# A change to a kernel

A Trainium2 kernel in raw Bass. Each change is traced through the code before it is run; then its result is given, and at the end why.

## The inputs

From the reference program:

~~~python
kernel_name = 'mk_hybrid_d1_jaxref_r8_9d45ff'
~~~

The reference program's inputs, by name, type and shape:

~~~text
L0_attn_a_x: float32 [8, 256, 128]
L0_attn_a_norm_scale: float32 [128]
L0_attn_a_in_w: float32 [128, 512]
L0_attn_a_in_b: float32 [512]
L0_attn_a_conv_w: float32 [4, 256]
L0_attn_a_conv_b: float32 [256]
L0_attn_a_xproj_w: float32 [256, 96]
L0_attn_a_dt_w: float32 [64, 256]
L0_attn_a_dt_b: float32 [256]
L0_attn_a_A_log: float32 [256, 16]
L0_attn_a_D: float32 [256]
L0_attn_a_out_w: float32 [256, 128]
L0_attn_a_out_b: float32 [128]
L0_attn_b_W_uv: float32 [128, 640]
L0_attn_b_b_uv: float32 [640]
L0_attn_b_gamma: float32 [2, 128]
L0_attn_b_beta: float32 [2, 128]
L0_attn_b_W_out: float32 [256, 128]
L0_attn_b_b_out: float32 [128]
L0_ffn_router_w: float32 [128, 8]
L0_ffn_w_gate: float32 [8, 128, 352]
L0_ffn_w_up: float32 [8, 128, 352]
L0_ffn_w_down: float32 [8, 352, 128]
~~~

## The kernel

This version passes the check below. Parts that the changes do not touch are left out, as marked.

~~~python
from contextlib import ExitStack
import concourse.bass as bass
from concourse import mybir
ALU = mybir.AluOpType
ACT = mybir.ActivationFunctionType
AX = mybir.AxisListType
F32 = mybir.dt.float32
F32R = mybir.dt.float32r
I32 = mybir.dt.int32
U32 = mybir.dt.uint32
P = 128
H = 128
T = 256
S = 8
NC = T // P
IT = 2
NS = 16
KC = 4
PAD = KC - 1
RK = 64
XP = 128
# ... lines 22 to 29 left out
NP = RP + NE
FILLS = 2 * NP + NE
NSUM = 2
NR0 = 3
NARROW = 1
ROWS = P
LOW = 32
HALF = 11 * P
COMB = NE * NC
NR = 4
NDA = 12
NST = 3
NCH = 3
CH = 4
EPS = 1e-5
# ... lines 45 to 56 stand in the diff
AT = {"second": 34.79, "norm": -4.82, "norm2": -0.41, "route": 0.77, "pair": 1.666, "down": 19.37, "expert": 1.526,
      "attend_norm": 0.93, "attend": 9.46, "attend_stretch": 1.443, "in": -145.26, "in_stretch": 1.709,
      "soft": -118.45, "early": -85.35, "early_step": 1.192, "late": -50.3, "late_step": 1.705, "scan": -77.19,
      "state": 4.201, "rows": 19.67, "dx": -5.39, "y0": -23.72, "m_out": -2.1, "m_gate": 3.1, "weights": -92.85}
PERIOD = 70.0
M_IN = {"m_stats": -1.8, "m_pow": -1.69, "m_nb": 0.04, "m_norm": 1.05, "m_turn": 1.91, "m_hi": 2.73, "m_lo": 3.18,
        "m_ph": 4.41, "m_pad": 5.67, "m_tap0": 6.43, "m_mul1": 5.59, "m_add1": 6.52, "m_mul2": 8.31, "m_add2": 8.69,
        "m_mul3": 8.7, "m_add3": 9, "m_h": 11.98, "m_xp": 13.65, "m_xe": 16.84, "bc_out": 21.18, "m_dt": 16.57, "m_bias": 6.0}
M_SOFT = {"m_abs": 7.44, "m_e": 9.01, "m_u": 9.7, "m_ln": 12.83, "m_v": 10.18, "m_pos": 12.47, "m_delta": 13.99}
M_GATE = {"m_pg": -2.62, "m_g": -1.21}
M_OUT = {"m_gate": 3.28, "m_out": 4.54, "m_res": 6.76}
NORM = {"n_stats": -0.39, "n_pow": 0.52, "n_nb": 2.24, "n_norm": 2.31, "n_turn": 3.82, "n_hi": 5.18, "n_lo": 4.61}
ROUTE = {"r_logits": -0.14, "r_top": 0.73, "r_index": 0.99, "r_th": 1.49, "r_w2": 1.94, "r_spread": 1.85,
         "r_weight": 2}
ATTEND = {"a_pb": -0.48, "a_b": -0.53, "a_qk": 0.98, "a_pu": 0.63, "a_u": 1.21, "a_sc": 1.77, "a_rl": 3.08,
          "a_sq": 3.73, "a_pv": 5.45, "a_v": 6.01, "a_av": 7.47, "a_ua": 9.31, "a_wo": 9.06, "a_x": 11.82, "a_bias": 5.0}
PAIR = {"gate": -0.06, "up": 1.07, "silu": 1.1, "inner": 2.04}
EXPERT = {"down": 0.81, "combine": 5.6}
EARLY = {"f1": [-2.9, -0.8, -0.1, 0.1], "f2": [1.8, 0.2, 0.3, 0.8, 0.8, 0.1, -1.0, -0.2],
         "scan": [0.6, -2.4, -1.9, -0.1], "state": [-0.065, 0.015, -0.017], "in": [-11.6, -1.1, -5.0, -0.2],
# ... lines 77 to 85 stand in the diff
         "m_lo": [0.1, -46.6, -0.3], "m_ph": [-4.4, -52.2, 1.3], "m_pad": [-0.2, -43.5, -0.8],
         "m_tap0": [0.8, -33.0, 0.1], "m_mul1": [0, -9.0, -0.0], "m_add1": [-6.5, -4.6, -1.5],
         "m_mul2": [-31.5, -2.77, -1.1], "m_add2": [-35.9, -3.0, -0.6], "m_mul3": [-3.1, 5.3, 0],
         "m_add3": [4.6, 8.8, 0], "m_h": [1.4, -0.1, 3.0], "m_xp": [-2.3, 8.7, 6.8], "m_xe": [-3.3, 7.2, -3.3],
         "bc_out": [-4.7, 4.8, -0.6], "m_dt": [5.5, 11.6, 3.3], "m_abs": [-4.7, -4.46, -12.3],
         "m_e": [0.1, -3.93, -5.4], "m_u": [0.5, -2.4, 1.7], "m_ln": [1.5, -5.2, 3.4], "m_v": [-7.1, 6.4, 1.4],
         "m_pos": [-1.5, 4.8, 0.5], "m_delta": [1.5, 9.2, -1.5], "m_gate": [0.2, 1.8, -1.1],
         "m_out": [0.1, 3.0, -0.3], "m_res": [-0.6, 0.1, 2.0], "m_dx": [-0.9, 2.9, 2.6], "m_y0": [5.8, 4.5, 7.8],
         "m_pg": [-65.8, 1.4, -2.3], "m_g": [37.4, -2.3, 0], "m_bias": [0, 0, 0]}
PACE = {
        "first": [-1.67, -3.17, -0.19, -1.68, -0.69, -0.75, -2.22, -0.11, -2.68, -3.12, -3.36, -4.47, -7.22, -6.73, -7.69, -10.14],
        "second": [0.18, 0.77, 0.96, -0.67, -0.43, 2.63, 1.52, 0.56, 1.46, 0.42, -0.22, 0.94, 0.2, -1.75, -2.32, 1.82],
        "third": [1.8, 0.2, 1.02, -0.62, -0.55, -0.5, -0.86, -0.36, -1.0, 3.38, 1.76, 1.27, -0.67, -0.75, -2.56, -2.6],
        "later": [0, 0.39, 2.32, 3.73, 1.82, 0.87, 2.31, 0.48, 0.47, -0.91, 0.48, 0.22, 0.63, -0.71, 0.51, -0.32]}
STATE = {"dbx": -2.07, "scan": -0.33, "mulC": 1.21, "sum": 4.35}
def start_of(s, which):
    last = s == S - 1
# ... lines 103 to 106 left out
QUEUE = sorted(((s, which) for s in range(S) for which in (1, 2)), key=lambda f: start_of(*f))
PLACE = {f: q for q, f in enumerate(QUEUE)}
def build_plan():
    plan = []
    def put(at, table, arg, stretch=1.0):
# ... lines 112 to 115 left out
    for q, (s, which) in enumerate(QUEUE):
# ... lines 117 to 121 left out
        for g in range(NE // GROUP):
            plan.append((at + AT["pair"] * (RP + g) + PAIR["inner"] + 0.2, "move", (q, g)))
        for e in range(NE):
            put(at + AT["down"] + AT["expert"] * e, EXPERT, (q, e))
        if which == 2:
            plan.append((at + AT["second"], "store", s))
    for s in range(S):
        f = PERIOD * s
        a = f + PERIOD if s < S - 1 else start_of(s - 1, 2)
# ... lines 131 to 134 left out
        scan = f + AT["scan"] + moved("scan", s)
        step = AT["state"] * (1 + moved("state", s))
        for n in range(NS):
# ... lines 138 to 143 left out
            plan.append((f + at, "decay", (s, n)))
            put(scan + step * n + PACE[("first", "second", "third", "later")[min(s, 3)]][n], STATE, (s, n))
        put(scan, {"m_dx": AT["dx"], "m_y0": AT["y0"]}, s)
        for c in range(NS // CH):
            plan.append((scan + step * (CH * c - 8) + AT["rows"], "rows", (s, c)))
        put(scan + step * NS + AT["m_out"], M_OUT, s)
        put(scan + AT["m_gate"], M_GATE, s)
    put(-PERIOD * 2 + AT["in"] - 60, {"setup": 0}, 0)
    put(AT["in"] + moved("in", 0), TAPS, 0)
    put(AT["in"] + moved("in", 0), WEIGHTS, 0)
    return [(name, arg) for _, name, arg in sorted(plan, key=lambda entry: entry[0])]
def norm_order(schedule):
    return {arg: l for l, arg in enumerate(arg for name, arg in schedule if name == "n_stats")}
# ... lines 157 to 162 left out
def build(nc, x, vecs, in_w, xproj_w, dt_w, out_w, gate_w, up_w, down_w, uv_w, wo_w, row_b, bias_rows, router_w, out):
    schedule = build_plan()
    norms = norm_order(schedule)
    with ExitStack() as ctx:
        def sb(name, shape, dt=F32):
            return ctx.enter_context(nc.sbuf_tensor(name, shape, dt))
# ... lines 169 to 172 left out
        bc = nc.dram_tensor("bc", (S, 2 * NS * T), F32).ap()
# ... lines 174 to 178 left out
        bias = sb("bias", [P, 2, H])
# ... lines 180 to 189 left out
        xpw = sb("xpw", [P, IT, XP])
        dtw = sb("dtw", [RK + 1, IT * P])
        outw = sb("outw", [P, IT, H])
# ... lines 193 to 203 left out
        X = sb("X", [P, S, NC, H])
# ... lines 205 to 216 left out
        gact = sb("gact", [P, IT, T])
        xe = sb("xe", [P, T])
        sp_e = sb("sp_e", [P, IT, T])
        sp_u = sb("sp_u", [P, IT, T])
        sp_p = sb("sp_p", [P, IT, T])
        delta = sb("delta", [P, IT, T])
        rows_ring = sb("rows_ring", [P, NCH * CH * 2 * T])
        rowsbc = rows_ring[:].rearrange("p (r n k t) -> p r n k t", r=NCH, n=CH, k=2)
        dA = sb("dA", [P, NDA, IT, T])
        st = sb("st", [P, NST, IT, T])
        yacc = sb("yacc", [P, 2, IT, T])
        n_bn = sb("n_bn", [P, NC, 6])
# ... lines 229 to 235 stand in the diff
        top8 = sb("top8", [P, NC, 8])
        idx8 = sb("idx8", [P, NC, 8], U32)
        half = sb("half", [P, NC])
        dth = sb("dth", [P, NC])
        w2 = sb("w2", [P, NC, 2])
        spread_w = sb("spread_w", [P, NC, 2, NE])
        wts = sb("wts", [P, 2, NC, NE])
        sg = sb("sg", [P, 2, 2, T])
        inner_ring = sb("inner_ring", [P, NP * 2 * T])
        inner = inner_ring[:].rearrange("p (r b t) -> p r b t", r=NP, b=2)
        moved_rows = sb("moved_rows", [REM, NE // GROUP, T])
        at_base, at_q, at_k = sb("at_base", [P, T]), sb("at_q", [P, T]), sb("at_k", [P, T])
        at_uv = sb("at_uv", [P, 4 * T])
        at_u = at_uv[:, 0:2 * T].rearrange("p (a t) -> p a t", a=2)
        at_v = at_uv[:, 2 * T:].rearrange("p (a t) -> p a t", a=2)
        at_s = sb("at_s", [P, 2, T])
# ... lines 252 to 258 stand in the diff
        def states_in(u, n):
            return two(rot[1]) if u == 0 and n % 2 else dbxps
        def v(col, n=1):
            return vec[:, col:col + n]
        def place(q, k):
            if q < NARROW:
                return NR0, q * FILLS + k
            return NR, (q - NARROW) * FILLS + k
        def bank_of(q, k):
            banks, i = place(q, k)
            return rot[NR - banks + i % banks]
        def emptied(q, k):
# ... lines 271 to 274 left out
            else:
                i -= banks
            q, k = first + i // FILLS, i % FILLS
            if k >= 2 * NP:
                return s["f_x"], COMB * q + NC * (k - 2 * NP + 1)
            return s["f_in" if k % 2 else "f_sg"], q * NP + k // 2 + 1
        def each(a):
            return a.unsqueeze(3).broadcast_to([P, NC, 2, NE])
        def run_schedule(share):
            for name, arg in schedule:
                if name in share:
                    share[name](arg)
# ... lines 287 to 313 stand in the diff
                    sp.dma_start(down[0:rows, :, k, :],
                                 down_w[:, k * P:k * P + rows, :].rearrange("e p h -> p e h")).then_inc(s["d_down"], 16)
            def bc_out(u):
                sp.wait_ge(s["m_xe"], u + 1)
                sp.dma_start(bc[u].rearrange("(r t) -> r t", t=T), xe[96:128, :]).then_inc(s["d_bc"], 16)
            def rows(arg):
                u, c = arg
                g = u * (NS // CH) + c
                if c == 0:
                    sp.wait_ge(s["d_bc"], 16 * (u + 1))
# ... lines 324 to 329 stand in the diff
                dst = rows_ring[:, (g % NCH) * CH * 2 * T:(g % NCH + 1) * CH * 2 * T]
                sp.dma_start(dst, src).then_inc(d_row[g % NCH], 16)
            def move(arg):
                q, g = arg
                if q:
                    sp.wait_ge(s["f_dn"], NE * (q - 1) + GROUP * (g + 1))
                for k in range(GROUP - 1):
                    r = g * (GROUP - 1) + k
                    if k == 0 or r % 2 == 0:
                        sp.wait_ge(s["f_in"], NP * q + r // 2 + 1)
                    sp.dma_start(moved_rows[32 * k:32 * (k + 1), g, :], inner[REM:P, r // 2, r % 2, :]).then_inc(s[f"d_mv{g}"], 16)
            def store(k):
# ... lines 342 to 349 stand in the diff
        def _(pool):
            def setup(_):
                nc.gpsimd.memset(ident[:], 0.0).then_inc(s["w_zero"], 1)
                pool.wait_ge(s["w_zero"], 1)
                nc.gpsimd.affine_select(out=ident[:], in_=ident[:], compare_op=ALU.not_equal, fill=1.0, base=0,
                                        pattern=[[-1, P]], channel_multiplier=1).then_inc(s["w_const"], 1)
                nc.gpsimd.memset(neghalf[:], -0.5).then_inc(s["w_zero"], 1)
                nc.gpsimd.memset(one_at[:], 0.0).then_inc(s["w_zero"], 1)
                nc.gpsimd.iota(iota_i[:], pattern=[[1, NE]], base=0, channel_multiplier=0).then_inc(s["w_iota"], 1)
                pool.wait_ge(s["w_zero"], 3)
                nc.gpsimd.affine_select(out=one_at[:], in_=one_at[:], compare_op=ALU.not_equal, fill=1.0, base=-RK,
                                        pattern=[[0, 1]], channel_multiplier=1).then_inc(s["w_msk"], 1)
# ... lines 362 to 364 left out
            def n_pow(arg):
                l = norms[arg]
                pool.wait_ge(s["n_var"], l + 1)
                if l:
                    pool.wait_ge(s["n_xm"], l)
                nc.gpsimd.tensor_tensor(n_r[:], n_ve[:, :, 0], neghalf[:], ALU.pow).then_inc(s["n_rstd"], 1)
            def m_bias(u):
                if u == 0:
                    pool.wait_ge(s["d_bias"], 16)
                pool.wait_ge(s["m_xm"], u + 1)
                nc.gpsimd.tensor_tensor(X[:, u], X[:, u], bias[:, 0:1, :].broadcast_to([P, NC, H]), ALU.add).then_inc(s["m_bs"], 1)
            def a_bias(a):
                pool.wait_ge(s["n_xm"], norms["a", a] + 1)
                nc.gpsimd.tensor_tensor(X[:, a], X[:, a], bias[:, 1:2, :].broadcast_to([P, NC, H]), ALU.add).then_inc(s["a_bs"], 1)
            def r_weight(q):
                pool.wait_ge(s["r_w2"], q + 1)
                pool.wait_ge(s["r_sp"], q + 1)
                nc.gpsimd.tensor_tensor(spread_w[:], spread_w[:], each(w2[:]), ALU.mult).then_inc(s["r_pw"], 1)
                pool.wait_ge(s["r_pw"], q + 1)
                if q > 1:
                    pool.wait_ge(s["f_x"], COMB * (q - 1))
                nc.gpsimd.tensor_tensor(wts[:, q % 2], spread_w[:, :, 0], spread_w[:, :, 1], ALU.add).then_inc(s["r_w"], 1)
            def conv_product(k):
                def product(u):
# ... lines 389 to 395 left out
                    nc.gpsimd.tensor_tensor(tap[:], xpad[:, :, k:k + T], w, ALU.mult).then_inc(s["m_tap"], 1)
# ... lines 397 to 406 left out
            def m_delta(u):
# ... lines 408 to 410 left out
                pool.wait_ge(s["m_ln"], u + 1)
# ... lines 412 to 414 left out
            def mulC(arg):
# ... lines 416 to 418 left out
                row = rowsbc[:, (i // CH) % NCH, n % CH, 1:2, :].broadcast_to([P, IT, T])
                nc.gpsimd.tensor_tensor(st[:, i % NST], st[:, i % NST], row, ALU.mult).then_inc(s["m_p"], 1)
            def sum_states(arg):
# ... lines 422 to 426 left out
                if n == 0:
                    pool.wait_ge(s["m_y0"], u + 1)
# ... lines 429 to 431 left out
            def m_gate(u):
# ... lines 433 to 436 left out
                nc.gpsimd.tensor_tensor(yacc[:, u % 2], yacc[:, u % 2], gact[:], ALU.mult).then_inc(s["m_yg"], 1)
            run_schedule({"setup": setup, "m_pow": m_pow, "n_pow": n_pow, "r_weight": r_weight, "m_bias": m_bias, "a_bias": a_bias, "m_mul1": conv_product(1), "m_add1": conv_sum(1),
                          "m_mul2": conv_product(2), "m_add2": conv_sum(2), "m_mul3": conv_product(3), "m_add3": conv_sum(3), "m_delta": m_delta, "mulC": mulC,
                          "sum": sum_states, "m_gate": m_gate})
        @block.scalar
        def _(act):
# ... lines 443 to 448 left out
            def setup(_):
                table("exp")
                act.wait_ge(s["d_vecs"], 16)
                nc.scalar.activation(A[:].rearrange("p a n -> p (a n)"), v(V_ALOG, IT * NS), ACT.Exp).then_inc(s["w_A"], 1)
            def split_in(_):
                act.wait_ge(s["d_inw"], 16)
                nc.scalar.copy(inw_hi[:], in_raw).then_inc(s["w_inhi"], 1)
            def split_rows(_):
                act.wait_ge(s["d_rowb"], 32)
                act.wait_ge(s["w_edge"], 1)
                nc.scalar.copy(rowb[0:1, :], rowb_raw[0:1, :])
                nc.scalar.copy(rowb[LOW:LOW + 1, :], rowb_raw[LOW:LOW + 1, :]).then_inc(s["w_bhi"], 1)
            def split_gate(k):
                def part(_):
                    act.wait_ge(s["d_gate"], 16)
                    half = slice(k * HALF, (k + 1) * HALF)
                    nc.scalar.copy(gate_hi[:, half], gate_raw[:, half]).then_inc(s["w_gh"], 1)
                return part
            def split_up(k):
                def part(_):
                    act.wait_ge(s["d_up"], 16)
                    half = slice(k * HALF, (k + 1) * HALF)
                    nc.scalar.copy(up_hi[:, half], up_raw[:, half]).then_inc(s["w_uh"], 1)
                return part
            def split_uv(_):
                act.wait_ge(s["d_rw"], 16)
                nc.scalar.copy(rw_hi, rw_raw[:]).then_inc(s["w_vh"], 1)
                act.wait_ge(s["d_uv"], 16)
                nc.scalar.copy(uv_hi[:], uv_raw).then_inc(s["w_vh"], 1)
            def m_norm(u):
# ... lines 479 to 481 left out
                for c in range(NC):
                    ins = nc.scalar.activation(m_xn[:, c, :], X[:, u, c, :], ACT.Identity, bias=m_b[:, c, 0:1],
                                               scale=m_r[:, c:c + 1])
                ins.then_inc(s["m_xm"], 1)
            def m_hi(u):
# ... lines 487 to 489 left out
                nc.scalar.activation(m_xhi[:], mamba(u)[:, 0:T], ACT.Copy, scale=v(V_NS)).then_inc(s["m_hi"], 1)
            def m_pad(u):
                act.wait_ge(s["m_ph"], u + 1)
                if u == 0:
                    act.wait_ge(s["w_edge"], 1)
                elif u == 1:
# ... lines 496 to 498 left out
                for it in range(IT):
                    ins = nc.scalar.activation(xpad[:, it, PAD:], two(mamba(u))[:, it], ACT.Identity, bias=v(V_INB + it))
                ins.then_inc(s["m_pad"], 1)
            def m_tap0(u):
# ... lines 503 to 505 left out
                for it in range(IT):
                    ins = nc.scalar.activation(conv[:, it], xpad[:, it, 0:T], ACT.Identity, bias=v(V_CB + it),
                                               scale=v(V_CW + it * KC))
                ins.then_inc(s["m_tap0"], 1)
            def m_h(u):
# ... lines 511 to 515 left out
                if u:
                    act.wait_ge(s["m_dx"], u)
                    act.wait_ge(s["m_y0"], u)
                    act.wait_ge(s["m_xp"], u)
                nc.scalar.activation(h[:], conv[:], ACT.Silu).then_inc(s["m_h"], 1)
            def m_g(u):
# ... lines 522 to 525 left out
                for it in range(IT):
                    ins = nc.scalar.activation(gact[:, it], two(mambaps if u else rot[3])[:, it], ACT.Silu, bias=v(V_INB + IT + it))
                ins.then_inc(s["m_g"], 1)
            def m_xe(u):
                act.wait_ge(s["m_xp"], u + 1)
# ... lines 531 to 535 left out
                nc.scalar.activation(xe[:], mamba(u)[:, 0:T], ACT.Identity, bias=one_at[:]).then_inc(s["m_xe"], 1)
# ... lines 537 to 542 left out
            def m_e(u):
                table("exp")
                act.wait_ge(s["m_abs"], u + 1)
                nc.scalar.activation(sp_e[:], sp_e[:], ACT.Exp, scale=-1.0).then_inc(s["m_e"], 1)
            def m_u(u):
                act.wait_ge(s["m_e"], u + 1)
                nc.scalar.activation(sp_u[:], sp_e[:], ACT.Copy, bias=1.0).then_inc(s["m_u"], 1)
            def m_ln(u):
                table("exp")
                act.wait_ge(s["m_u"], u + 1)
                act.wait_ge(s["m_v"], u + 1)
                nc.scalar.activation(sp_e[:], sp_u[:], ACT.Ln).then_inc(s["m_ln"], 1)
            def m_y0(u):
# ... lines 556 to 558 left out
                for it in range(IT):
                    ins = nc.scalar.activation(yacc[:, u % 2, it], h[:, it], ACT.Copy, scale=v(V_D + it))
                ins.then_inc(s["m_y0"], 1)
            def decay(arg):
                u, n = arg
                i = u * NS + n
                table("exp")
                act.wait_ge(s["m_delta"], u + 1)
                if i == 0:
                    act.wait_ge(s["w_A"], 2)
                    act.wait_ge(s["w_edge"], 1)
                if i >= NDA:
                    act.wait_ge(s["m_scan"], i - NDA + 1)
# ... lines 572 to 587 stand in the diff
                kind, k = arg
                act.wait_ge(s["n_xt"], l + 1)
                if kind == "q" and k >= 2:
                    act.wait_ge(s["f_U"], NP * (k - 1))
                    act.wait_ge(s["r_lg"], k - 1)
                elif kind == "a" and k:
                    act.wait_ge(s["a_pv"], k)
                nc.scalar.copy(xhi[k % 2 if kind == "q" else "A"][:], chainps[:, 0:T]).then_inc(s["n_hi"], 1)
            def r_th(q):
                table("silu")
                act.wait_ge(s["r_top"], NC * (q + 1))
                nc.scalar.activation(half[:], top8[:, :, 1], ACT.Copy, scale=-0.5).then_inc(s["r_half"], 1)
                act.wait_ge(s["r_half"], q + 1)
                for c in range(NC):
                    ins = nc.scalar.activation(dth[:, c:c + 1], top8[:, c, 0:1], ACT.Tanh, bias=half[:, c:c + 1], scale=0.5)
                ins.then_inc(s["r_th"], 1)
            def r_w2(q):
                act.wait_ge(s["r_th"], q + 1)
                if q:
                    act.wait_ge(s["r_w"], q)
                nc.scalar.activation(w2[:, :, 0], dth[:], ACT.Copy, bias=0.5, scale=0.5)
                nc.scalar.activation(w2[:, :, 1], dth[:], ACT.Copy, bias=0.5, scale=-0.5).then_inc(s["r_w2"], 1)
# ... lines 610 to 617 left out
            def a_b(a):
                table("silu")
                act.wait_ge(s["a_pb"], a + 1)
                nc.scalar.activation(at_base[:], chainps[:, 0:T], ACT.Silu, bias=v(V_UVB + 2)).then_inc(s["a_b"], 1)
            def a_qk(a):
# ... lines 623 to 627 left out
                nc.scalar.activation(at_q[:], at_base[:], ACT.Identity, bias=qvec[:, 1:2], scale=qvec[:, 0:1])
                nc.scalar.activation(at_k[:], at_base[:], ACT.Identity, bias=v(V_BETA + 1),
                                     scale=v(V_GAMMA + 1)).then_inc(s["a_qk"], 1)
            def a_u(a):
                table("silu")
                act.wait_ge(s["a_pu"], a + 1)
                if a:
                    act.wait_ge(s["a_wo"], a)
                for k in range(2):
                    ins = nc.scalar.activation(at_u[:, k], two(chainps)[:, k], ACT.Silu, bias=v(V_UVB + k))
                ins.then_inc(s["a_u"], 1)
            def a_v(a):
                table("silu")
                act.wait_ge(s["a_pv"], a + 1)
                if a:
                    act.wait_ge(s["a_av"], a)
                nc.scalar.activation(at_v[:], two(chainps), ACT.Silu).then_inc(s["a_v"], 1)
            def a_rl(a):
# ... lines 646 to 653 stand in the diff
                nc.scalar.activation(at_s[:], at_s[:], ACT.Square).then_inc(s["a_sq"], 1)
# ... lines 655 to 661 stand in the diff
        def _(dve):
            chain = [0]
            def mark(ins):
                chain[0] += 1
                ins.then_inc(s["v_chain"], 1)
                return chain[0]
            def link():
                dve.wait_ge(s["v_chain"], chain[0])
            def setup(_):
                mark(nc.vector.memset(ones_rows[:].bitcast(F32), 0.0))
                nc.vector.memset(zeros[:], 0.0).then_inc(s["w_zeros"], 1)
                nc.vector.memset(rowb[:].bitcast(F32), 0.0)
                link()
                for k in (0, LOW):
# ... lines 676 to 678 left out
            def split_in(_):
# ... lines 680 to 683 left out
                nc.vector.tensor_scalar(a, a, -1.0, None, ALU.mult).then_inc(s["w_A"], 1)
            def lo_rows(_):
                dve.wait_ge(s["w_bhi"], 1)
                nc.vector.tensor_tensor(rowb[LOW:LOW + 1, :], rowb_raw[LOW:LOW + 1, :],
                                        rowb[LOW:LOW + 1, :].bitcast(F32), ALU.subtract).then_inc(s["w_blo"], 1)
                dve.wait_ge(s["w_iota"], 1)
                nc.vector.tensor_copy(iota8[:], iota_i[:]).then_inc(s["w_io8"], 1)
                mark(nc.vector.tensor_scalar(qvec[:, 0:1], v(V_GAMMA), 1.0 / T, None, ALU.mult))
                nc.vector.tensor_scalar(qvec[:, 1:2], v(V_BETA), 1.0 / T, None, ALU.mult).then_inc(s["w_q"], 1)
            def split_gate(k):
                def part(_):
                    dve.wait_ge(s["w_gh"], k + 1)
                    half = slice(k * HALF, (k + 1) * HALF)
                    nc.vector.tensor_tensor(gate_lo[:, half], gate_raw[:, half], gate_hi[:, half].bitcast(F32),
                                            ALU.subtract).then_inc(s["w_gl"], 1)
                return part
            def split_up(k):
                def part(_):
                    dve.wait_ge(s["w_uh"], k + 1)
                    half = slice(k * HALF, (k + 1) * HALF)
                    nc.vector.tensor_tensor(up_lo[:, half], up_raw[:, half], up_hi[:, half].bitcast(F32),
                                            ALU.subtract).then_inc(s["w_ul"], 1)
                return part
            def split_uv(_):
                dve.wait_ge(s["w_vh"], 1)
                nc.vector.tensor_tensor(rw_lo, rw_raw[:], rw_hi.bitcast(F32), ALU.subtract).then_inc(s["w_vl"], 1)
                dve.wait_ge(s["w_vh"], 2)
                nc.vector.tensor_tensor(uv_lo[:], uv_raw, uv_hi[:].bitcast(F32), ALU.subtract).then_inc(s["w_vl"], 1)
            def pairs(column):
                return column.broadcast_to([P, NC, 2])
            def norm_stats(u, bn, mv):
                for c in range(NC):
                    mark(nc.vector.bn_stats(bn[:, c, :], X[:, u, c, :]))
                link()
                for c in range(NC):
                    mark(nc.vector.bn_aggr(mv[:, c, :], bn[:, c, :]))
                link()
            def m_stats(u):
# ... lines 722 to 729 stand in the diff
                                        ALU.mult, ALU.add).then_inc(s["m_var"], 1)
            def m_nb(u):
                dve.wait_ge(s["m_rstd"], u + 1)
                nc.vector.scalar_tensor_tensor(out=m_b[:], in0=pairs(m_mv[:, :, 0:1]), scalar=-1.0,
                                               in1=pairs(m_r[:].unsqueeze(2)), op0=ALU.mult, op1=ALU.mult).then_inc(s["m_nb"], 1)
            def m_lo(u):
                dve.wait_ge(s["m_hi"], u + 1)
                nc.vector.scalar_tensor_tensor(out=m_xlo[:], in0=mamba(u)[:, 0:T], scalar=v(V_NS),
                                               in1=m_xhi[:].bitcast(F32), op0=ALU.mult,
                                               op1=ALU.subtract).then_inc(s["m_lo"], 1)
            def m_conv(u):
                if u:
                    return
                dve.wait_ge(s["m_tap0"], 1)
                for k in range(1, KC):
                    for it in range(IT):
                        ins = nc.vector.scalar_tensor_tensor(out=conv[:, it], in0=xpad[:, it, k:k + T],
                                                             scalar=v(V_CW + it * KC + k), in1=conv[:, it],
                                                             op0=ALU.mult, op1=ALU.add)
# ... lines 749 to 753 left out
            def m_v(u):
                dve.wait_ge(s["m_e"], u + 1)
                nc.vector.scalar_tensor_tensor(out=two(mamba(u)), in0=two(mamba(u)), scalar=0.0, in1=sp_e[:], op0=ALU.max,
                                               op1=ALU.add).then_inc(s["m_v"], 1)
            def m_pos(u):
                dve.wait_ge(s["m_v"], u + 1)
                dve.wait_ge(s["m_u"], u + 1)
                nc.vector.scalar_tensor_tensor(out=sp_p[:], in0=sp_u[:], scalar=-1.0, in1=two(mamba(u)), op0=ALU.add,
                                               op1=ALU.subtract).then_inc(s["m_pos"], 1)
            def m_delta(u):
# ... lines 764 to 766 left out
                dve.wait_ge(s["m_ln"], 1)
                nc.vector.tensor_tensor(delta[:], sp_e[:], sp_p[:], ALU.subtract).then_inc(s["m_delta"], 1)
            def m_dx(u):
# ... lines 770 to 772 left out
                nc.vector.tensor_tensor(dxps, delta[:], h[:], ALU.mult).then_inc(s["m_dx"], 1)
            def dbx(arg):
# ... lines 775 to 778 left out
                dve.wait_ge(d_row[g % NCH], 16 * (g // NCH + 1))
                if u:
                    dve.wait_ge(s["m_scan"], i)
                elif n > 1:
                    dve.wait_ge(s["m_scan"], n - 1)
                row = rowsbc[:, g % NCH, n % CH, 0:1, :].broadcast_to([P, IT, T])
                nc.vector.tensor_tensor(states_in(u, n), dxps, row, ALU.mult).then_inc(s["m_dbx"], 1)
            def scan(arg):
# ... lines 787 to 797 left out
                nc.vector.tensor_tensor_scan(out=st[:, i % NST].rearrange(flat), data0=dA[:, i % NDA].rearrange(flat),
                                             data1=states_in(u, n).rearrange(flat), initial=0.0, op0=ALU.mult,
                                             op1=ALU.add).then_inc(s["m_scan"], 1)
            def m_gate(u):
# ... lines 802 to 804 left out
                dve.wait_ge(s["m_g"], u + 1)
                nc.vector.tensor_tensor(yacc[:, u % 2], two(rot[0]), gact[:], ALU.mult).then_inc(s["m_yg"], 1)
            def m_res(u):
                dve.wait_ge(s["m_out"], u + 1)
                dve.wait_ge(s["m_bs"], u + 1)
                nc.vector.tensor_tensor(X[:, u], X[:, u], two(mambaps[:, 0:T]), ALU.add).then_inc(s["m_x1"], 1)
            def n_stats(arg):
                kind, k = arg
                u = k if kind == "a" else QUEUE[k][0]
                if kind == "a":
                    dve.wait_ge(s["f_x"], COMB * (PLACE[u, 1] + 1))
                elif QUEUE[k][1] == 1:
# ... lines 817 to 829 stand in the diff
                dve.wait_ge(s["n_hi"], norms[arg] + 1)
                nc.vector.tensor_tensor(xlo[key][:], chainps[:, 0:T], xhi[key][:].bitcast(F32),
                                        ALU.subtract).then_inc(s["n_lo"], 1)
            parts = chainps[:, T:T + 2 * NC * NE].rearrange("p (c k e) -> p c e k", c=NC, k=2)
            logit = chainps[:, T + 2 * NC * NE:T + 3 * NC * NE].rearrange("p (c e) -> p c e", c=NC)
            def logits(c):
                return logit[:, c]
            def r_top(q):
                dve.wait_ge(s["r_lg"], q + 1)
                mark(nc.vector.tensor_reduce(logit, parts, AX.X, ALU.add))
                link()
                if q:
                    dve.wait_ge(s["r_th"], q)
                for c in range(NC):
                    nc.vector.max(top8[:, c, :], logits(c)).then_inc(s["r_top"], 1)
            def r_index(q):
                for c in range(NC):
                    dve.wait_ge(s["r_top"], NC * q + c + 1)
                    nc.vector.max_index(idx8[:, c, :], top8[:, c, :], logits(c)).then_inc(s["r_dd"], 1)
            def r_spread(q):
                dve.wait_ge(s["r_dd"], NC * (q + 1))
                if q == 0:
                    dve.wait_ge(s["w_io8"], 1)
                else:
                    dve.wait_ge(s["r_w"], q)
                expert = iota8[:].unsqueeze(1).unsqueeze(1).broadcast_to([P, NC, 2, NE])
                nc.vector.tensor_tensor(spread_w[:], expert, each(idx8[:, :, 0:2]), ALU.is_equal).then_inc(s["r_sp"], 1)
            def inner_step(arg):
# ... lines 858 to 863 left out
                nc.vector.tensor_tensor(inner[:, j], sg[:, k % 2], two(bank_of(q, 2 * j + 1)), ALU.mult).then_inc(s["f_in"], 1)
            def combine(arg):
                q, e = arg
                u, _ = QUEUE[q]
                dve.wait_ge(s["f_dn"], NE * q + e + 1)
                if e == 0:
                    dve.wait_ge(s["r_w"], q + 1)
                for c in range(NC):
                    i = COMB * q + NC * e + c
                    if e:
                        dve.wait_ge(s["f_x"], i - 1)
                    part = bank_of(q, 2 * NP + e)[:, c * H:(c + 1) * H]
                    nc.vector.scalar_tensor_tensor(out=X[:, u, c, :], in0=part, scalar=wts[:, q % 2, c, e:e + 1],
                                                   in1=X[:, u, c, :], op0=ALU.mult, op1=ALU.add).then_inc(s["f_x"], 1)
            def a_ua(a):
                dve.wait_ge(s["a_av"], a + 1)
                dve.wait_ge(s["a_u"], a + 1)
                nc.vector.tensor_tensor(at_u[:], at_u[:], two(chainps), ALU.mult).then_inc(s["a_ua"], 1)
            def a_x(a):
                dve.wait_ge(s["a_wo"], a + 1)
                dve.wait_ge(s["a_bs"], a + 1)
                nc.vector.tensor_tensor(X[:, a], X[:, a], two(chainps[:, 0:T]), ALU.add).then_inc(s["a_x"], 1)
# ... lines 886 to 892 stand in the diff
        def _(pe):
            reader = {"chain": None, "mamba": None, "second": None}
            def free(bank):
                if reader[bank]:
                    sem, value = reader[bank]
                    pe.wait_ge(s[sem], value)
            def transposes(bank, src):
                for c in range(NC):
                    ins = nc.tensor.transpose(bank[:, c * P:(c + 1) * P], src[:, c * P:(c + 1) * P], ident[:])
                return ins
            def three(bank, w, xv, start=True, stop=True):
                nc.tensor.matmul(bank, w[0], xv[0], start=start, stop=False)
# ... lines 905 to 908 left out
            def warm(bank, count):
                for _ in range(count):
                    nc.tensor.matmul(bank[:, 0:P], ident[:], ident[:], start=True, stop=True)
            def add_zeros(bank, count):
                for _ in range(count):
                    nc.tensor.matmul(bank[0:P // 2, 0:P], zeros[:], ident[:], start=False, stop=False)
            def m_turn(u):
                if u == 0:
                    pe.wait_ge(s["w_const"], 1)
                    warm(chainps, WARM["m_turn"])
# ... lines 919 to 922 left out
            def project(u, bank, first_tile, sem):
# ... lines 924 to 928 left out
                ins.then_inc(s[sem], 1)
            def m_ph(u):
                if u == 0:
                    warm(chainps, WARM["m_ph"])
                free(bank_name(u))
                project(u, mamba(u), 0, "m_ph")
# ... lines 935 to 944 left out
            def m_xp(u):
                if u == 0:
                    warm(chainps, WARM["m_xp"])
                    pe.wait_ge(s["d_xpw"], 16)
                free(bank_name(u))
                pe.wait_ge(s["m_h"], u + 1)
                for it in range(IT):
                    ins = nc.tensor.matmul(mamba(u)[:, 0:T], xpw[:, it, :], h[:, it], start=it == 0, stop=it == IT - 1)
                ins.then_inc(s["m_xp"], 1)
                reader[bank_name(u)] = ("m_xe", u + 1)
            def m_dt(u):
                if u == 0:
                    pe.wait_ge(s["d_dtw"], 16)
                free(bank_name(u))
                for it in range(IT):
                    ins = nc.tensor.matmul(two(mamba(u))[:, it], dtw[:, it * P:(it + 1) * P], xe[0:RK + 1, :],
# ... lines 961 to 963 left out
            def m_out(u):
                if u == 0:
                    pe.wait_ge(s["d_outw"], 16)
                free("mamba")
                pe.wait_ge(s["m_yg"], u + 1)
                for c in range(NC):
                    bank = mambaps[:, c * H:(c + 1) * H]
                    for it in range(IT):
                        ins = nc.tensor.matmul(bank, yacc[:, u % 2, it, c * P:(c + 1) * P], outw[:, it, :], start=it == 0,
                                               stop=it == IT - 1)
                ins.then_inc(s["m_out"], 1)
                if u < NSUM:
                    warm(rot[0] if u else chainps, WARM["out"])
                reader["mamba"] = ("m_x1", u + 1)
            def n_turn(arg):
                l = norms[arg]
                free("chain")
                pe.wait_ge(s["n_xm"], l + 1)
                transposes(chainps, n_xn[:].rearrange("p c h -> p (c h)")).then_inc(s["n_xt"], 1)
                reader["chain"] = ("n_lo", l + 1)
            def r_logits(q):
# ... lines 985 to 992 left out
                ins.then_inc(s["r_lg"], 1)
                reader["chain"] = ("r_dd", NC * (q + 1))
            def sum_states(arg):
# ... lines 996 to 1001 left out
                if n == 0:
                    pe.wait_ge(s["w_zeros"], 1)
                    pe.wait_ge(s["m_y0"], u + 1)
                    nc.tensor.matmul(two(rot[0]), ident[:], yacc[:, u % 2], start=True, stop=False)
                if n > NS // 2:
                    add_zeros(rot[0], WARM["sum"])
# ... lines 1008 to 1015 left out
            def gate(arg):
# ... lines 1017 to 1020 left out
                elif q == 0 and 2 * j < NR0:
                    pe.wait_ge(s["m_g"], 1)
                elif q == NARROW and j == 0:
                    pe.wait_ge(s["m_yg"], NSUM)
                else:
                    sem, value = emptied(q, 2 * j)
                    pe.wait_ge(sem, value)
                if j == 0:
                    pe.wait_ge(s["n_lo"], norms["q", q] + 1)
                products(bank_of(q, 2 * j), (gate_hi, gate_lo), q, j).then_inc(s["f_G"], 1)
            def up(arg):
# ... lines 1032 to 1035 left out
                else:
                    sem, value = emptied(q, 2 * j + 1)
                    pe.wait_ge(sem, value)
                products(bank_of(q, 2 * j + 1), (up_hi, up_lo), q, j).then_inc(s["f_U"], 1)
            def lower(arg):
                q, e = arg
                if q == 0 and e == 0:
                    pe.wait_ge(s["d_down"], 16 * NB)
                sem, value = emptied(q, 2 * NP + e)
                pe.wait_ge(sem, value)
# ... lines 1046 to 1049 left out
                for c in range(NC):
                    for n, (pair, half, rows) in enumerate(down_tiles(e)):
                        cols = slice(c * P, (c + 1) * P)
                        act_in = moved_rows[0:rows, half, cols] if pair is None else inner[0:rows, pair, half, cols]
                        ins = nc.tensor.matmul(bank_of(q, 2 * NP + e)[:, c * H:(c + 1) * H], act_in, down[0:rows, e, n, :],
# ... lines 1055 to 1072 left out
            def a_pv(a):
                free("chain")
                if a == 0:
                    pe.wait_ge(s["w_blo"], 1)
# ... lines 1077 to 1090 left out
            def a_av(a):
                free("chain")
                pe.wait_ge(s["a_sq"], a + 1)
                for k in range(2):
                    for c in range(NC):
                        ins = nc.tensor.matmul(two(chainps)[:, k], at_v[:, c, k * P:(k + 1) * P], at_s[:, c],
# ... lines 1097 to 1099 left out
            def a_wo(a):
                free("chain")
                if a == 0:
                    pe.wait_ge(s["d_wo"], 16)
# ... lines 1104 to 1109 left out
            run_schedule({"m_turn": m_turn, "m_ph": m_ph, "m_pg": m_pg, "m_xp": m_xp, "m_dt": m_dt, "sum": sum_states, "m_out": m_out,
                          "n_turn": n_turn, "r_logits": r_logits, "gate": gate, "up": up, "down": lower, "a_pb": a_pb,
                          "a_pu": a_pu, "a_pv": a_pv, "a_sc": a_sc, "a_av": a_av, "a_wo": a_wo})
def kernel(**inputs):
# ... lines 1114 to 1128 left out
    xproj = w[a + "xproj_w"].reshape(IT, P, RK + 2 * NS)
    xproj_w = np.zeros((P, IT, XP), np.float32)
    xproj_w[:, :, 0:RK] = xproj[:, :, 0:RK].transpose(1, 0, 2)
    xproj_w[:, :, 96:128:2] = xproj[:, :, RK:RK + NS].transpose(1, 0, 2)
    xproj_w[:, :, 97:128:2] = xproj[:, :, RK + NS:].transpose(1, 0, 2)
    def tiles(weights):
        w3 = weights.transpose(1, 0, 2)
        parts = [w3[:, e, 0:2 * P] for e in range(NE)]
        for g in range(0, NE, GROUP):
            for k in range(GROUP - 1):
                parts += [w3[:, g + k, 2 * P:], w3[:, g + GROUP - 1, 2 * P + 32 * k:2 * P + 32 * (k + 1)]]
        return np.concatenate(parts, axis=1)
    row_b = np.tile(uv_b[2 * P:4 * P], 2).reshape(1, -1)
    bias_rows = np.concatenate([w[a + "out_b"], w[b + "b_out"]]).reshape(1, -1)
    laid = {
# ... lines 1144 to 1146 left out
        "xproj_w": xproj_w,
        "dt_w": np.concatenate([w[a + "dt_w"], w[a + "dt_b"].reshape(1, -1)], axis=0),
        "out_w": w[a + "out_w"].reshape(IT, P, H).transpose(1, 0, 2),
        "gate_w": tiles(w[f + "w_gate"]),
        "up_w": tiles(w[f + "w_up"]),
# ... lines 1152 to 1155 left out
        "bias_rows": bias_rows,
# ... lines 1157 to 1167 left out
~~~

## The check

Each version is built for the chip and then run in the instruction-level simulator with its race detector on. The run must end, and the outputs must be finite and agree with the reference within bounds. A version can fail by a data race, a semaphore race, a deadlock, NaN or inf, wrong values, a read of memory that it has not written, or a refusal by the build. The simulator fills memory that was never written with NaN and refuses most reads of bytes that still belong to an earlier tile.

## Change 1, to the kernel above

~~~diff
--- before.py
+++ after.py
@@ -45,12 +45,12 @@
 RMS_EPS = 1e-6
 V_NS, V_INB, V_CW, V_CB, V_ALOG, V_D, V_UVB, V_GAMMA, V_BETA, V_END = 0, 1, 5, 13, 15, 47, 49, 52, 54, 56
 SEMS = """
- d_mv0 d_mv1 d_vecs d_x0 d_x1 d_xs d_inw d_xpw d_dtw d_outw d_rowb d_bias d_gate d_up d_down d_uv d_wo d_rw
+ d_mv0 d_mv1 d_vecs d_x0 d_xs d_inw d_xpw d_dtw d_outw d_rowb d_bias d_gate d_up d_down d_uv d_wo d_rw
  d_bc d_r0 d_r1 d_r2 d_out
  w_zero w_zeros w_const w_iota w_io8 w_msk w_edge w_A w_inhi w_inlo w_q w_bhi w_blo w_gh w_gl w_uh w_ul w_vh w_vl v_chain
  m_var m_rstd m_nb m_xm m_xt m_hi m_lo m_ph m_pad m_tap0 m_tap m_sum m_conv0 m_h m_xp m_xe m_dt m_abs m_e m_u m_ln m_v m_pos m_delta m_dx m_y0
  m_pg m_g m_dA m_dbx m_scan m_p m_ysum m_yacc m_yg m_out m_bs m_x1
- n_var n_rstd n_nb n_xm n_xt n_hi n_lo r_lg r_top r_dd r_half r_th r_sp r_pw r_w2 r_w
+ n_var n_rstd n_neg n_xc n_xm n_xt n_hi n_lo r_lg r_top r_dd r_half r_th r_sp r_pw r_w2 r_w
  f_G f_U f_sg f_in f_dn f_x
  a_pb a_b a_qk a_pu a_u a_pv a_v a_sc a_rl a_sq a_av a_ua a_wo a_bs a_x
 """.split()
@@ -77,9 +77,9 @@
          "soft": [-6.6, 7.8, 2.8, 2.0], "early": [-9.8, -6.6, -5.6, 0.6], "late": [-19.2, 7.0, 2.3, 0.9],
          "attend": [1.6, -2.0, -0.8, -2.4, -1.6, -1.5, -0.8, 1.5]}
 TAPS = {"split_in": -14.04, "lo_in": 2.72, "split_rows": 43.71, "lo_rows": 46.83, "h_table": 3.55}
-WARM = {"m_turn": 8, "m_ph": 2, "m_xp": 22, "sum": 2, "out": 6}
+WARM = {"m_turn": 8, "m_ph": 2, "m_xp": 16, "sum": 2, "out": 6}
 WEIGHTS = {"split_gate0": 17.8, "split_gate1": 17.85, "lo_gate0": 19.81, "lo_gate1": 22.15, "split_up0": 37.75,
-           "split_up1": 64.87, "split_uv": 75.62, "load_x": 80.0, "load_down": 90, "lo_up0": 143.91, "lo_up1": 148.91,
+           "split_up1": 64.87, "split_uv": 75.62, "load_down": 90, "lo_up0": 143.91, "lo_up1": 148.91,
            "lo_uv": 146.97}
 SHIFT = {"m_stats": [2.4, -68.2, -1.1], "m_pow": [-13.1, -63.5, -0.0], "m_nb": [2.0, -65.6, -0.1],
          "m_norm": [-11.5, -57.9, 1.4], "m_turn": [-28.1, -59.0, 1.3], "m_hi": [-1.5, -56.4, -0.0],
@@ -229,7 +229,7 @@
         n_mv = sb("n_mv", [P, NC, 2])
         n_ve = sb("n_ve", [P, NC, 2])
         n_r = sb("n_r", [P, NC])
-        n_b = sb("n_b", [P, NC, 2])
+        n_b = sb("n_b", [P, NC])
         n_xn = sb("n_xn", [P, NC, H])
         xhi = {k: sb(f"xhi_{k}", [P, T], F32R) for k in (0, 1, "A")}
         xlo = {k: sb(f"xlo_{k}", [P, T], F32R) for k in (0, 1, "A")}
@@ -252,7 +252,7 @@
         gate_raw, up_raw = inner_ring[:, 0:FW], inner_ring[:, FW:2 * FW]
         uv_raw = at_uv[:, 0:640]
         in_raw = rows_ring[:, 0:2 * IT * P]
-        rowb_raw = at_s[0:LOW + 1].rearrange("p a t -> p (a t)")
+        rowb_raw = rows_ring[0:LOW + 1, 4096:4096 + 4 * P]
         d_row = [s["d_r0"], s["d_r1"], s["d_r2"]]
         def mamba(u):
             return rot[2] if u == 1 else mambaps
@@ -287,27 +287,24 @@
         block = ctx.enter_context(nc.Block())
         @block.sync
         def _(sp):
-            def seq(k, n):
-                return x[k * T:(k + n) * T, :].rearrange("(s c p) h -> p (s c) h", c=NC, p=P)
-            def tiles(k, n):
-                return X[:, k:k + n].rearrange("p s c h -> p (s c) h")
             def setup(_):
+                def seq(k, n):
+                    return x[k * T:(k + n) * T, :].rearrange("(s c p) h -> p (s c) h", c=NC, p=P)
+                def tiles(k, n):
+                    return X[:, k:k + n].rearrange("p s c h -> p (s c) h")
                 sp.dma_start(tiles(0, 1), seq(0, 1)).then_inc(s["d_x0"], 16)
                 sp.dma_start(in_raw, in_w).then_inc(s["d_inw"], 16)
                 sp.dma_start(vec[:], vecs).then_inc(s["d_vecs"], 16)
-                sp.dma_start(gate_raw, gate_w).then_inc(s["d_gate"], 16)
-                sp.dma_start(xpw[:], xproj_w).then_inc(s["d_xpw"], 16)
-                sp.dma_start(dtw[:], dt_w).then_inc(s["d_dtw"], 16)
-                sp.dma_start(tiles(1, 1), seq(1, 1)).then_inc(s["d_x1"], 16)
-                sp.dma_start(up_raw, up_w).then_inc(s["d_up"], 16)
-                sp.dma_start(outw[:], out_w).then_inc(s["d_outw"], 16)
-                sp.dma_start(bias[:], bias_rows.rearrange("o (k h) -> (o k) h", k=2).partition_broadcast(P)).then_inc(s["d_bias"], 16)
+                for sem, dst, src in (("d_xpw", xpw[:], xproj_w), ("d_dtw", dtw[:], dt_w), ("d_outw", outw[:], out_w)):
+                    sp.dma_start(dst, src).then_inc(s[sem], 16)
                 for k in (0, LOW):
                     sp.dma_start(rowb_raw[k:k + 1, :], row_b).then_inc(s["d_rowb"], 16)
+                sp.dma_start(bias[:], bias_rows.rearrange("o (k h) -> (o k) h", k=2).partition_broadcast(P)).then_inc(s["d_bias"], 16)
+                sp.dma_start(tiles(1, S - 1), seq(1, S - 1)).then_inc(s["d_xs"], 16)
+                sp.dma_start(gate_raw, gate_w).then_inc(s["d_gate"], 16)
+                sp.dma_start(up_raw, up_w).then_inc(s["d_up"], 16)
                 for sem, dst, src in (("d_rw", rw_raw[:], router_w), ("d_uv", uv_raw, uv_w), ("d_wo", wo[:], wo_w)):
                     sp.dma_start(dst, src).then_inc(s[sem], 16)
-            def load_x(_):
-                sp.dma_start(tiles(2, S - 2), seq(2, S - 2)).then_inc(s["d_xs"], 16)
             def load_down(_):
                 for k in range(NB):
                     rows = min(P, FI - k * P)
@@ -324,6 +321,8 @@
                 if g < NCH:
                     if g == 0:
                         sp.wait_ge(s["w_inlo"], 1)
+                    elif g == NCH - 1:
+                        sp.wait_ge(s["w_blo"], 1)
                 else:
                     sp.wait_ge(s["m_p"], CH * (g - NCH + 1))
                 src = bc[u, c * CH * 2 * T:(c + 1) * CH * 2 * T].partition_broadcast(P)
@@ -342,8 +341,8 @@
                 sp.wait_ge(s["f_x"], COMB * (PLACE[k, 2] + 1))
                 rows_out = out[k * T:(k + 1) * T, :].rearrange("(c p) h -> p c h", p=P)
                 sp.dma_start(rows_out, X[:, k]).then_inc(s["d_out"], 16)
-            run_schedule({"setup": setup, "load_down": load_down, "load_x": load_x, "bc_out": bc_out, "rows": rows, "move": move, "store": store})
-            for sem in ("d_x1", "d_xs", "d_wo", "d_rw", "d_uv"):
+            run_schedule({"setup": setup, "load_down": load_down, "bc_out": bc_out, "rows": rows, "move": move, "store": store})
+            for sem in ("d_xs", "d_wo", "d_rw", "d_uv"):
                 sp.wait_ge(s[sem], 16)
             sp.wait_ge(s["d_out"], 16 * S)
         @block.gpsimd
@@ -572,16 +571,23 @@
                 for it in range(IT):
                     ins = nc.scalar.activation(dA[:, i % NDA, it, 1:], delta[:, it, 1:], ACT.Exp, scale=A[:, it, n:n + 1])
                 ins.then_inc(s["m_dA"], 1)
-            def n_norm(arg):
+            def n_nb(arg):
                 l = norms[arg]
                 kind, k = arg
                 u = k if kind == "a" else QUEUE[k][0]
-                act.wait_ge(s["n_nb"], l + 1)
+                act.wait_ge(s["n_var"], l + 1)
+                nc.scalar.activation(n_b[:], n_mv[:, :, 0], ACT.Copy, scale=-1.0).then_inc(s["n_neg"], 1)
+                act.wait_ge(s["n_neg"], l + 1)
                 if l:
                     act.wait_ge(s["n_xt"], l)
                 for c in range(NC):
-                    ins = nc.scalar.activation(n_xn[:, c, :], X[:, u, c, :], ACT.Identity, bias=n_b[:, c, 0:1],
-                                               scale=n_r[:, c:c + 1])
+                    nc.scalar.activation(n_xn[:, c, :], X[:, u, c, :], ACT.Identity, bias=n_b[:, c:c + 1]).then_inc(s["n_xc"], 1)
+            def n_norm(arg):
+                l = norms[arg]
+                act.wait_ge(s["n_rstd"], l + 1)
+                for c in range(NC):
+                    act.wait_ge(s["n_xc"], NC * l + c + 1)
+                    ins = nc.scalar.activation(n_xn[:, c, :], n_xn[:, c, :], ACT.Copy, scale=n_r[:, c:c + 1])
                 ins.then_inc(s["n_xm"], 1)
             def n_hi(arg):
                 l = norms[arg]
@@ -646,8 +652,6 @@
                 act.wait_ge(s["a_sc"], a + 1)
                 if a:
                     act.wait_ge(s["a_av"], a)
-                else:
-                    act.wait_ge(s["w_blo"], 1)
                 nc.scalar.activation(at_s[:], two(chainps), ACT.Relu).then_inc(s["a_rl"], 1)
             def a_sq(a):
                 act.wait_ge(s["a_rl"], a + 1)
@@ -655,7 +659,7 @@
             run_schedule({"setup": setup, "split_in": split_in, "split_rows": split_rows, "h_table": lambda _: table("silu"), "split_gate0": split_gate(0), "split_gate1": split_gate(1),
                           "split_uv": split_uv, "split_up0": split_up(0), "split_up1": split_up(1),
                           "m_norm": m_norm, "m_hi": m_hi, "m_pad": m_pad, "m_tap0": m_tap0, "m_h": m_h, "m_g": m_g, "m_xe": m_xe, "m_abs": m_abs,
-                          "m_e": m_e, "m_u": m_u, "m_ln": m_ln, "m_y0": m_y0, "decay": decay, "n_norm": n_norm,
+                          "m_e": m_e, "m_u": m_u, "m_ln": m_ln, "m_y0": m_y0, "decay": decay, "n_nb": n_nb, "n_norm": n_norm,
                           "n_hi": n_hi, "r_th": r_th, "r_w2": r_w2, "silu": silu, "a_b": a_b, "a_qk": a_qk, "a_u": a_u,
                           "a_v": a_v, "a_rl": a_rl, "a_sq": a_sq})
         @block.vector
@@ -722,8 +726,6 @@
                 if u == 0:
                     dve.wait_ge(s["d_x0"], 16)
                 elif u == 1:
-                    dve.wait_ge(s["d_x1"], 16)
-                elif u == 2:
                     dve.wait_ge(s["d_xs"], 16)
                 norm_stats(u, m_bn, m_mv)
                 nc.vector.tensor_scalar(m_ve[:], pairs(m_mv[:, :, 1:2]), 1.0 + RMS_EPS, RMS_EPS * EPS,
@@ -817,13 +819,11 @@
                     dve.wait_ge(s["m_x1"], u + 1)
                 else:
                     dve.wait_ge(s["a_x"], u + 1)
+                if norms[arg]:
+                    dve.wait_ge(s["n_neg"], norms[arg])
+                    dve.wait_ge(s["n_rstd"], norms[arg])
                 norm_stats(u, n_bn, n_mv)
                 nc.vector.tensor_scalar(n_ve[:], pairs(n_mv[:, :, 1:2]), EPS, None, ALU.add).then_inc(s["n_var"], 1)
-            def n_nb(arg):
-                l = norms[arg]
-                dve.wait_ge(s["n_rstd"], l + 1)
-                nc.vector.scalar_tensor_tensor(out=n_b[:], in0=pairs(n_mv[:, :, 0:1]), scalar=-1.0,
-                                               in1=pairs(n_r[:].unsqueeze(2)), op0=ALU.mult, op1=ALU.mult).then_inc(s["n_nb"], 1)
             def n_lo(arg):
                 kind, k = arg
                 key = k % 2 if kind == "q" else "A"
@@ -886,7 +886,7 @@
             run_schedule({"setup": setup, "lo_in": split_in, "lo_rows": lo_rows, "lo_gate0": split_gate(0), "lo_gate1": split_gate(1),
                           "lo_uv": split_uv, "lo_up0": split_up(0), "lo_up1": split_up(1), "m_gate": m_gate,
                           "m_stats": m_stats, "m_nb": m_nb, "m_lo": m_lo, "m_mul1": m_conv, "m_v": m_v, "m_pos": m_pos, "m_delta": m_delta, "m_dx": m_dx,
-                          "dbx": dbx, "scan": scan, "m_res": m_res, "n_stats": n_stats, "n_nb": n_nb, "n_lo": n_lo,
+                          "dbx": dbx, "scan": scan, "m_res": m_res, "n_stats": n_stats, "n_lo": n_lo,
                           "r_top": r_top, "r_index": r_index, "r_spread": r_spread,
                           "inner": inner_step, "combine": combine, "a_ua": a_ua, "a_x": a_x})
         @block.tensor
~~~

### Trace

1. Diff in order.
 - SEMS: `d_x1` and `n_nb` go, `n_neg` and `n_xc` come, so the count is unchanged.
 - `WARM["m_xp"]` goes from 22 to 16. `load_x` leaves WEIGHTS.
 - `n_b` goes from [P, NC, 2] to [P, NC].
 - `rowb_raw` moves from `at_s` to `rows_ring[0:33, 4096:4608]`.
 - SP setup is reordered. Sequences 1..7 load in one DMA on `d_xs`, and `load_x` is dropped.
 - `rows` gets a wait on `w_blo` at g = 2. The SP tail no longer waits on `d_x1`.
 - ACT gets a new `n_nb` (negated mean and centring), and `n_norm` now only scales, in place.
 - `a_rl` loses its `w_blo` wait.
 - `m_stats` waits `d_xs` at u = 1.
 - `n_stats` gains waits on `n_neg` and `n_rstd`. The DVE `n_nb` is removed.

2. Names. `n_pow` uses `n_var`, `n_xm` and `n_rstd`, all kept. No printed line still uses `s["n_nb"]` or `d_x1`. `m_nb` is a separate semaphore and stays. `load_x` is gone from both the table and the share.

3. The `rowb_raw` bytes. `rows_ring` has 3*4*2*256 = 6144 columns, in slots of 2048: 0..2047, 2048..4095, 4096..6143. `in_raw` is columns 0..511. `rowb_raw` takes 4096..4607, inside slot 2, 512 columns wide. `row_b` is `np.tile` of 256 values twice, 512, so the shapes match. Partitions 0 and 32 are written by the two DMAs, and `split_rows` waits `d_rowb` for 32 before reading exactly those rows. Nothing unwritten is read.

4. Can a row DMA land on `rowb_raw` too early? g = 0 writes slot 0 and g = 1 writes slot 1. g = 2 writes slot 2 and waits `w_blo` >= 1. The DVE subtraction that increments `w_blo` is the last reader. It waits `w_bhi`, attached to the second of two ACT copies. The first copy (row 0) has no increment of its own, but ACT is a strict FIFO by the Trainium skill's PSUM page, which does not spell out completion order. PE likewise depends on both copies of `rowb` through this chain (`a_pv` waits `w_blo`), so the second copy's increment stands for both. g = 5 and later wait on `m_p` and follow g = 2 in SP order. The overwrite is ordered.

5. Does that wait close a cycle? `lo_rows` sits near -145.26 + 46.83 = -98.4 and `split_rows` near -101.5, before the shared shift for "in". They need `d_rowb` (issued in setup without a wait), `w_edge`, and `w_iota` from Pool setup. The rows DMA with c = 2 of u = 0 lies around the scan at -77 or later. None of those producers depends on row slot 2, so the wait is met.

6. `at_s` no longer holds raw data. `a_rl` writes all of `at_s[:]` before `a_sq` reads it. The removed wait protected only the old alias. PE still takes `w_blo` in `a_pv` for `rowb`. Nothing is lost.

7. X loads. `tiles(1, 7)` is 14 blocks of 128, and `seq(1, 7)` is rows 256..2047, also 14 blocks per partition. X[:, 0] has its own DMA and semaphore. `m_stats(1)` waits `d_xs` 16. Does u = 2 read without a wait? DVE passed `d_xs` at u = 1, and the only increments are from the single DMA, so all seven sequences have landed. m_stats for u = 1 is shifted by -68.2 and u = 2 by -1.1 against a period of 70, so u = 1 comes first. ACT reads X in `m_norm` behind the variance chain (its waits are left out), and Pool's `m_bias` waits `m_xm`. Other engines follow DVE.

8. SP reorder. The gate, up, rw, uv and wo DMAs keep their own destinations and semaphores, and readers wait 16 on each (`d_rowb` 32). Later issue changes time only. Fewer warm matmuls in `m_xp` change only scratch writes to `chainps`, from the same engine.

9. `n_nb` on ACT, first trip l = 0. It waits `n_var` 1. `norm_stats` ends with `link()` after `bn_aggr`, and `n_var` is on the following op, so `n_mv` is complete. Copy with scale -1.0 writes `n_b` [P, 2] from `n_mv[:, :, 0]` [P, 2] and raises `n_neg` to 1; ACT then waits `n_neg` 1, so the bias pointer is not stale. That matters, since the skill's Vector page reports a stale read of a ScalarE accumulator output used as the next op's scale. Two Identity ops add `n_b[:, c:c+1]`, raising `n_xc` to 1 and 2. `n_norm` waits `n_rstd` 1, then `n_xc` 1 and 2 before each in-place scaling, and raises `n_xm`. The result is (X - mean) * r, the same as before.

10. l = 1 and a general l. `n_xn` is overwritten only after `n_xt` >= l, meaning the previous transposes are done. `n_b` is rewritten after `n_norm(l-1)` waited on every `n_xc` of its norm, so its readers finished. `n_xc` targets are 2l+1 and 2l+2, with 2l increments from earlier trips. `n_r` is rewritten by Pool only after `n_xm` >= l.

11. DVE side: with `n_nb` gone, what protects `n_mv` and `n_ve`? `n_stats(l)` waits `n_neg` >= l, so ACT has read `n_mv` of l-1, and `n_rstd` >= l, so Pool has read `n_ve`. Both precede `norm_stats`. For the last norm the same counts hold, one increment per norm.

12. X itself is now read in `n_nb`. `n_var` follows the DVE waits on `m_x1`, `a_x` or `f_x`. The next writers, `a_bias` and `combine`, are behind `n_xm` directly or through `n_hi` and the expert chain; `n_xm` follows both centring reads.

13. Deadlock on ACT? `n_nb(l)` waits `n_xt` l, which needs `n_norm(l-1)` earlier in ACT order. Offsets are 2.24 and 2.31, so the next `n_nb` would have to fall within about 0.07 of the previous one to invert them. The old DVE order already needed `n_nb(l-1)` before `n_stats(l)`, as both used `n_mv`, so norms lie at least about 2.6 apart. The body of `put` is left out, but SHIFT prints no `n_` entry. `n_stats(l)` waiting on `n_neg` l thus refers to an earlier plan entry.

14. Operands. A Copy with a [P, 1] scale pointer is already the form in `m_y0`, and Identity with a pointer bias is the form of `at_base`-like ops. Copy, Identity and their in-place use touch SBUF only. `n_b` shrinks slightly.

15. Weighing. The riskiest new accesses are the slot 2 overlay, closed by `sp.wait_ge(s["w_blo"], 1)`, and the reuse of `n_mv`, closed by `dve.wait_ge(s["n_neg"], norms[arg])`. The in-place scale is closed by the `n_xc` wait. What remains is the hidden plan order. The forecast is a pass.

Verdict before the run: it passes the check (chance of passing: 88 in 100).

### Result

The version passed the check.

## Why change 1 passed

A near version failed with a data race:

~~~text
RaceCondition: Single-core race (core 0)
WRITE(n_ve) without proper synchronization with prior op READ(n_ve) which is Pool instruction #119, but this WRITE is only synchronized with Pool instructions through #117.
Prior Instruction I-637 :  PL TensorTensor wait:S[n_xm]>=4 out=[dt.float32@n_r_set:[[2, 128], [1, 2]]] in=[dt.float32@n_ve_set:[[4, 128], [2, 2]], dt.float32@neghalf_set:[[2, 128], [1, 2]]] op=AluOpType.pow  update:S[n_rstd]++1
[cut]
~~~

From that version to this one:

~~~diff
--- before.py
+++ after.py
@@ -822,4 +822,5 @@
                 if norms[arg]:
                     dve.wait_ge(s["n_neg"], norms[arg])
+                    dve.wait_ge(s["n_rstd"], norms[arg])
                 norm_stats(u, n_bn, n_mv)
                 nc.vector.tensor_scalar(n_ve[:], pairs(n_mv[:, :, 1:2]), EPS, None, ALU.add).then_inc(s["n_var"], 1)
~~~

The fragile place is `n_ve`, which Pool reads in `n_pow` and DVE rewrites in the next `n_stats`. The passing kernel had no explicit guard there. DVE's own `n_nb` ran `dve.wait_ge(s["n_rstd"], l + 1)`, so DVE had seen the `pow` complete before its next statistics. The change moves `n_nb` to ACT, and that wait leaves DVE with it. Two waits are added to `n_stats`: `dve.wait_ge(s["n_neg"], norms[arg])` covers the read of `n_mv`, which is new on ACT, and `dve.wait_ge(s["n_rstd"], norms[arg])` replaces the lost wait and covers Pool's read of `n_ve`.

The near version lacks only the second line. ACT's negation and Pool's `pow` both start from `n_var`, so `n_neg` proves nothing about Pool's `pow` of the same norm. The message names `WRITE(n_ve)` against the Pool TensorTensor that waits `S[n_xm]>=4` and updates `n_rstd`. By the code that is `n_pow` at l = 4, so the write is likely the `n_ve` update of `n_stats` at l = 5, after `n_neg` >= 5. With the line present, `n_rstd` >= 5 requires that `pow` to be complete. The rule, that a rewrite must be ordered behind each reader, comes from the message; which wait carries it comes from the code.

The trace in hindsight. The forecast was right, and step 11 decided it: it gave `n_neg` to ACT's read of `n_mv` and `n_rstd` to Pool's read of `n_ve`. Step 15 ranks the reuse of `n_mv` with `n_neg` and omits the reuse of `n_ve`, which the near run shows to be a race without `n_rstd`.

Step 4 rests on a guess: "the second copy's increment stands for both". DVE reads only the second row, so the row 0 copy is ordered before the slot 2 DMA only through ACT's order. The simulator accepted it; completion order on the chip is not run. Step 13 rests on the left-out body of `put`; the pass settles the deadlock doubt. Step 7 notes left-out waits in `m_norm`.

To carry over. When a step moves from one engine to another, list the waits its old engine loses and check, for each scratch buffer that engine rewrites later, every reader separately.
